# A change to a kernel

A Trainium2 kernel in raw Bass. Each change is traced through the code before it is run; then its result is given, and at the end why.

## The inputs

From the reference program:

~~~python
kernel_name = 'mk_vit_tower_cls_d2_tok_img256_r4_2bd8d9'
~~~

The reference program's inputs, by name, type and shape:

~~~text
x: float32 [4, 64, 64, 64]
cls_tok: float32 [1, 1, 64]
L0_tok_norm_w: float32 [64]
L0_tok_norm_b: float32 [64]
L0_tok_fc_w: float32 [1, 64]
L0_tok_fc_b: float32 [1]
L0_attn_Wqkv: float32 [64, 1536]
L0_attn_bqkv: float32 [1536]
L0_attn_W0: float32 [512, 64]
L0_attn_b0: float32 [64]
L0_ffn_ln1_w: float32 [64]
L0_ffn_ln2_w: float32 [64]
L0_ffn_wq: float32 [64, 64]
L0_ffn_wk: float32 [32, 64]
L0_ffn_wv: float32 [32, 64]
L0_ffn_wo: float32 [64, 64]
L0_ffn_router_w: float32 [8, 64]
L0_ffn_w1: float32 [8, 170, 64]
L0_ffn_w2: float32 [8, 64, 170]
L0_ffn_w3: float32 [8, 170, 64]
L1_attn_eig_vals: float32 [24]
L1_attn_eig_vecs: float32 [512, 24]
L1_attn_m_u: float32 [64, 64, 3]
L1_attn_m_phi: float32 [1536, 64]
L1_attn_m_y: float32 [64, 2, 64]
L1_ffn_w1s: float32 [255, 64]
L1_ffn_b1s: float32 [255]
L1_ffn_w2s: float32 [255, 64, 64]
L1_ffn_b2s: float32 [255, 64]
~~~

## The kernel

This version passes the check below. Parts that the changes do not touch are left out, as marked.

~~~python
from contextlib import ExitStack
import numpy as np
import concourse.bass as bass
from concourse import mybir
ALU = mybir.AluOpType
ACT = mybir.ActivationFunctionType
AX = mybir.AxisListType
F32 = mybir.dt.float32
I32 = mybir.dt.int32
U32 = mybir.dt.uint32
BF16 = mybir.dt.bfloat16
B, D, N = 4, 64, 2049
# ... lines 13 to 21 left out
    before = (p[:, None] < p[None, :]) * 1.0
# ... lines 23 to 31 left out
        self.eng, self.sem, self.n = eng, sem, 0
# ... lines 33 to 43 left out
    def sb(self, name, shape, dt=F32):
        return self.ctx.enter_context(self.nc.sbuf_tensor(f"{self.stage}_{name}", shape, dt))
    def ps(self, name, shape, dt=F32):
        return self.ctx.enter_context(self.nc.psum_tensor(f"{self.stage}_{name}", shape, dt))
    def sem(self, name):
        self.sems.append(self.nc.alloc_semaphore(f"{self.stage}_{name}"))
        return self.sems[-1]
def stage_select(nc, x, cls_tok, norm_w, norm_b, fc_w, fc_b, consts, h_out, padded):
    NB = NTOK // 128
    with ExitStack() as ctx:
# ... lines 54 to 59 left out
        C = r.sb("C", [128, 8 * 128])
        vec = r.sb("vec", [128, 8])
        G = r.sb("G", [128, 2])
        S = r.sb("S", [128, 128])
# ... lines 64 to 77 left out
        T = r.sb("T", [128, 1], I32)
# ... lines 79 to 93 left out
        loaded = r.sem("loaded")
# ... lines 95 to 97 left out
        turned = r.sem("turned")
        turned_out = r.sem("turned_out")
# ... lines 100 to 103 left out
        dch = r.sem("dch")
# ... lines 105 to 116 left out
        stored = r.sem("stored")
# ... lines 118 to 125 left out
        xv = x.rearrange("b d h w -> b d (h w)")
        NCH = 2 * NTOK // 512
        flat = lambda t: t[:, :, :].rearrange("p g n -> p (g n)")
        NLOAD = 16 * (4 + 1 + 10)
        with nc.Block() as block:
# ... lines 131 to 237 left out
            def _(dve):
# ... lines 239 to 322 left out
                for k in range(2 * NB):
# ... lines 324 to 326 left out
                    dve.wait_ge(packed[1], k + 1)
                    if k >= 1:
                        dve.wait_ge(placed[1], k)
# ... lines 330 to 336 stand in the diff
    AHEAD = 3
    HALVES = [(0, 6), (6, NC)]
    with ExitStack() as ctx:
        r = Room(nc, ctx, name)
        T = [r.sb(f"T{k}", [128, WN]) for k in range(1 + len(kinds))]
# ... lines 342 to 345 left out
        eps = r.sb("eps", [128, len(kinds)])
        pS = r.ps("pS", [128, 8, 512])
        loaded = [r.sem(f"loaded{j}") for j in range(PARTS)]
        small_loaded = r.sem("small_loaded")
        padded = r.sem("padded")
        summed = r.sem("summed")
# ... lines 352 to 356 left out
        stored = r.sem("stored")
# ... lines 358 to 369 left out
        cols = [(PW * j, min(PW * (j + 1), 2 * N)) for j in range(PARTS)]
# ... lines 371 to 376 left out
        with nc.Block() as block:
            @block.sync
            def _(sp):
                for j, (c0, c1) in enumerate(cols):
                    for side in range(2):
                        sp.dma_start(T[0][64 * side:64 * side + 64, c0:c1], h_in[:, 2 * side * N + c0:2 * side * N + c1]).then_inc(loaded[j], 16)
                    if j == 0:
                        sp.dma_start(mean[:, :], consts[:, 128 * MEAN64:128 * MEAN64 + 128]).then_inc(small_loaded, 16)
# ... lines 385 to 390 stand in the diff
                        for side in range(2):
                            e = c1 + out.shape[1] - B * N if side == 1 and j == PARTS - 1 else c1
                            sp.dma_start(out[:, 2 * side * N + c0:2 * side * N + e], T[k + 1][64 * side:64 * side + 64, c0:e]).then_inc(stored, 16)
                sp.wait_ge(stored, 32 * PARTS * len(outs))
            @block.tensor
            def _(pe):
                pe.wait_ge(small_loaded, 16 * NL)
                pe.wait_ge(padded, 1)
                for n, (what, k, c) in enumerate(order):
                    if n >= 8:
                        was, wk, wc = order[n - 8]
                        pe.wait_ge(centred if was == "mean" else log_out, NC * wk + wc + 1)
                    if what == "mean":
                        wait_input(pe, NC * k + c)
                        nc.tensor.matmul(slot(n + 1), mean[:, :], T[k][:, cut(c)], start=True, stop=True).then_inc(summed, 1)
                    else:
                        pe.wait_ge(squared, NC * k + c + 1)
# ... lines 408 to 413 stand in the diff
                    src = T[k]
                    if kinds[k] == "ln":
                        pool.wait_ge(centred, s + 1)
                        src = T[k + 1]
                    if c >= 3:
                        pool.wait_ge(summed, number["var", k, c - 3])
                    elif k > 0:
                        pool.wait_ge(summed, number["var", k - 1, NC - 1])
                    nc.gpsimd.tensor_tensor(SQ[:, c % 3, :], src[:, cut(c)], src[:, cut(c)], ALU.mult).then_inc(squared, 1)
            @block.scalar
            def _(act):
                act.wait_ge(padded, 1)
                for k in range(len(kinds)):
                    for c0, c1 in HALVES:
                        for c in range(c0, c1):
# ... lines 429 to 431 left out
                            act.wait_ge(summed, n)
# ... lines 433 to 437 left out
            def _(dve):
# ... lines 439 to 451 left out
                for s, (k, c) in enumerate(steps):
                    wait_input(dve, s)
                    if kinds[k] == "ln":
                        n = number["mean", k, c]
                        dve.wait_ge(summed, n)
# ... lines 457 to 461 left out
def stage_attn(nc, h_in, xn, wqkv, bqkv, w0, b0, consts, h_out):
    HEADS, HP = 8, 4
    M3 = N // 3
    TT, NT = 121, 17
# ... lines 466 to 468 left out
    PAD = 128
    MH = (M3 + 1) // 2
    SPANS = ((0, MH), (MH, M3 - MH))
    NTURN = B * HP
# ... lines 473 to 481 stand in the diff
        WvT = r.sb("WvT", [128, HP * 3, 65])
        WVO = r.sb("WVO", [65, 3, HP, 128])
        xqk = r.sb("xqk", [128, 2, 2, M3])
        xv = r.sb("xv", [65, 2, PAD + M3 + PAD])
# ... lines 486 to 492 left out
        VW = r.sb("VW", [128, 2, NT, 2, 64])
        WV = r.sb("WV", [128, NT, 2, 64])
        acc = r.sb("acc", [128, NT, 64])
# ... lines 496 to 502 stand in the diff
        Dg = r.sb("Dg", [128, 2, 2 * NT])
        DF = r.sb("DF", [128, 2 * NT, 3])
        EE = r.sb("EE", [128, 2 * NT, 3])
        nM = r.sb("nM", [128, 2 * NT])
        De = r.sb("De", [128, 2 * NT])
        En = r.sb("En", [128, 2 * NT])
# ... lines 509 to 518 stand in the diff
        eye = C[:, 128 * EYE:128 * EYE + 128]
        G = [(g, min(8, NT - g)) for g in range(0, NT, 8)]
        GV = [(g, min(4, NT - g)) for g in range(0, NT, 4)]
        DW = 4 * TT
# ... lines 523 to 546 left out
        def tile_parts(t):
            return [(c, TT * t - M3 * c) for c in range(3) if TT * t < M3 * (c + 1) and TT * (t + 1) > M3 * c]
        def token_runs(g0, n):
            runs = []
            for c in range(3):
                a, b = max(TT * g0, M3 * c), min(TT * (g0 + n), M3 * (c + 1))
                if a < b:
                    runs.append((c, a - M3 * c, b - a, a - TT * g0))
            return runs
        def bank_runs(g0, n):
            return [(4 * o * 128, run) for o in range((n + 3) // 4) for run in token_runs(g0 + 4 * o, min(4, n - 4 * o))]
        with nc.Block() as block:
            @block.sync
# ... lines 560 to 570 stand in the diff
                    for h in range(2):
                        sp.dma_start(W0[64 * h:64 * h + 64, hp, h, :], w0v[hp, h]).then_inc(S["loaded"], 16)
                sp.dma_start(bo[:, :], b0.rearrange("(p a) -> p a", a=1)).then_inc(S["loaded"], 16)
                sp.dma_start(xv[0:64, 0, PAD:PAD + M3], xsv[:, 2, 0, :]).then_inc(S["staged"], 16)
                sp.dma_start(hr[:, :], hv[:, 0, :]).then_inc(S["resid"], 16)
                def swap(turn):
                    par = turn % 2
                    sp.wait_ge(S["side_out"], NPR if turn == 0 else own(turn - 1, DL - 1))
                    sp.wait_ge(S["half_out"], NPR * (turn + 1))
                    for a in range(2):
                        to, of = slice(64 * a, 64 * a + 64), slice(64 - 64 * a, 128 - 64 * a)
                        sp.dma_start(k2[to, par, 0:N], k[of, par, 0:N]).then_inc(S["swapped"], 16)
                        sp.dma_start(q2[to, par, :], q[of, par, :]).then_inc(S["swapped"], 16)
                swap(0)
                for turn in range(NTURN):
                    b, hp = turn // HP, turn % HP
                    if hp == 1 and b > 0:
                        sp.wait_ge(S["y_ready"], len(G) * b)
                        sp.dma_start(ov[:, b - 1, :], Y[:, :]).then_inc(S["stored"], 16)
                        sp.dma_start(hr[:, :], hv[:, b, :]).then_inc(S["resid"], 16)
                    if hp == 0 and b + 1 < B:
                        sp.wait_ge(S["staged"], 80 * (b + 1))
                        if b > 0:
                            sp.wait_ge(S["side_done"], own(turn - 1, NVW - 1))
                        for half in range(2):
                            for kind in range(2):
                                sp.dma_start(xqk[64 * half:64 * half + 64, kind, (b + 1) % 2, :], xsv[:, kind, b + 1, :]).then_inc(S["staged"], 16)
                        sp.dma_start(xv[0:64, (b + 1) % 2, PAD:PAD + M3], xsv[:, 2, b + 1, :]).then_inc(S["staged"], 16)
# ... lines 599 to 604 left out
            def _(pool):
# ... lines 606 to 616 left out
                    nc.gpsimd.tensor_tensor(pr[:, 0:N], q[:, par, :], k[:, par, 0:N], ALU.mult).then_inc(S["prod_ready"], 1)
                    nc.gpsimd.tensor_tensor(ql[:, 2:4], halves[:, 0:2], q[:, par, N - 1:N].to_broadcast((128, 2)), ALU.mult).then_inc(S["prod_ready"], 1)
                def gather(turn):
# ... lines 620 to 623 left out
                    nc.gpsimd.tensor_tensor(WV[0:TT, :, :, :].rearrange("p t h o -> p (t h) o"),
                                            VW[0:TT, par, :, :, :].rearrange("p t h o -> p (t h) o"), wide, ALU.mult).then_inc(S["gathered"], 1)
                    pool.wait_ge(S["gathered"], turn * 3 + 1)
                    if hp == 0:
                        if b > 0:
                            pool.wait_ge(S["turned"], len(G) * b)
                        nc.gpsimd.tensor_tensor(acc[0:TT, :, :], WV[0:TT, :, 0, :], WV[0:TT, :, 1, :], ALU.add).then_inc(S["gathered"], 2)
                    else:
                        nc.gpsimd.tensor_tensor(WV[0:TT, :, 0, :], WV[0:TT, :, 0, :], WV[0:TT, :, 1, :], ALU.add).then_inc(S["gathered"], 1)
                        pool.wait_ge(S["gathered"], turn * 3 + 2)
                        nc.gpsimd.tensor_tensor(acc[0:TT, :, :], acc[0:TT, :, :], WV[0:TT, :, 0, :], ALU.add).then_inc(S["gathered"], 1)
                    pool.wait_ge(S["gathered"], turn * 3 + 3)
# ... lines 636 to 642 left out
            @block.tensor
            def _(pe):
                pe.wait_ge(S["w_loaded"], 64)
                pe.wait_ge(S["permuted"], HP * 3 + HP)
                for hp in range(HP):
                    ins = nc.tensor.transpose(ring[:, 1, 4 * hp:4 * hp + 3], Bp[:, hp, :, :].rearrange("c h q -> c (h q)"), eye[0:3, 0:3])
                ins.then_inc(S["wt_turned"], 1)
                pe.wait_ge(S["staged"], 64)
                def slot_free(kind, turn, n):
                    i = number[kind, turn, n] - 4
                    if i >= 0:
                        kind, turn, n = jobs[i]
                        if kind == "score":
                            pe.wait_ge(S["exp_done"], turn * PER + n + 1)
                        elif kind == "side":
                            pe.wait_ge(S["side_out"], own(turn, n))
                            if NVW <= n < DL:
                                pe.wait_ge(S["half_out"], NPR * (turn + 1) + n - NVW + 1)
                        else:
                            pe.wait_ge(S["y_ready"], len(G) * turn + n + 1)
                def project(turn, i, pP):
# ... lines 664 to 669 left out
                    ins.then_inc(S["side_done"], 1)
                for i in range(NPR):
                    if i >= 1:
                        pe.wait_ge(S["side_out"], i)
                        pe.wait_ge(S["half_out"], i)
# ... lines 675 to 734 left out
                for turn in range(NTURN):
                    b, hp, par = turn // HP, turn % HP, turn % 2
                    pe.wait_ge(S["swapped"], 64 * (turn + 1))
                    for n in range(PER):
# ... lines 739 to 741 left out
                        lo, hi = (k, k2) if h == 0 else (k2, k)
# ... lines 743 to 754 left out
            def _(act):
# ... lines 756 to 765 left out
                def piece_out(turn, i, pP):
                    hp, par, c = turn % HP, turn % 2, i // 2
                    cols = slice(M3 * c, M3 * c + MH)
# ... lines 769 to 784 left out
                def side(turn, j):
# ... lines 786 to 804 left out
                    else:
                        rows = pP[0:TT, 0:512].rearrange("p (i g x) -> p g i x", g=4, x=32)
                        by_tile = lambda t: t.rearrange("p (g i h) -> p g i h", g=4, i=4)
                        nc.scalar.copy(by_tile(Dg[0:TT, par, 0:2 * NT - 2]), rows[:, :, :, 0:2])
                        nc.scalar.activation(by_tile(NM[0:TT, par, 0:2 * NT - 2, 2]), rows[:, :, :, 2:4], ACT.Copy, scale=-1.0).then_inc(S["side_out"], 1)
                def weights(turn):
# ... lines 811 to 827 left out
            def _(dve):
# ... lines 829 to 840 left out
                def piece_half(turn, i, pP):
                    hp, par, c = turn % HP, turn % 2, i // 2
                    cols = slice(M3 * c + MH, M3 * c + M3)
# ... lines 844 to 847 left out
                        nc.vector.tensor_scalar(k[:, par, cols], pP[:, 512:512 + M3 - MH], bT[:, hp, c:c + 1], None, ALU.add).then_inc(S["half_out"], 1)
# ... lines 849 to 855 left out
                    nc.vector.tensor_reduce(nM[0:TT, :], NM[0:TT, par, :, :], AX.X, ALU.min).then_inc(S["joined"], 1)
# ... lines 857 to 859 left out
                    nc.vector.tensor_tensor(De[0:TT, :], nM[0:TT, :], Dg[0:TT, par, :], ALU.add).then_inc(S["diff_ready"], 1)
# ... lines 861 to 863 left out
                    nc.vector.tensor_tensor(EE[0:TT, :, :], EE[0:TT, :, :], SS[0:TT, par, :, :], ALU.mult).then_inc(S["joined"], 1)
                    dve.wait_ge(S["joined"], turn * 4 + 2)
                    nc.vector.tensor_reduce(den[0:TT, :], EE[0:TT, :, :], AX.X, ALU.add).then_inc(S["joined"], 1)
# ... lines 867 to 871 left out
                    nc.vector.tensor_tensor(at[0:TT, :], En[0:TT, :], den[0:TT, :], ALU.mult).then_inc(S["at_ready"], 1)
                def add_residual(b, j):
# ... lines 874 to 880 left out
                    for bank, (c, m, w, o) in bank_runs(t0, nt):
                        cols = slice(3 * m + c, 3 * (m + w - 1) + c + 1, 3)
# ... lines 883 to 905 left out
                dve.wait_ge(S["max_ready"], NTURN * PER)
# ... lines 907 to 911 left out
def rope_tables():
# ... lines 913 to 918 left out
    sin[:, :hd // 2] *= -1
    out = np.zeros((2, QT_N * QT_T, 6, hd), np.float32)
    for k, tab in enumerate((cos, sin)):
# ... lines 922 to 928 stand in the diff
    NG = len(GR)
    NU = B * NG
    GW = 4 * T
# ... lines 932 to 934 left out
    for u in range(NU):
        g0, k = GR[u % NG]
        P1 += [(u, h, t, kg, min(4, t + 1 - 4 * kg)) for t in range(g0, g0 + k) for h in range(H) for kg in range(t // 4 + 1)]
# ... lines 938 to 959 left out
    for n, (u, s, t0, k) in enumerate(P2):
# ... lines 961 to 964 left out
        if H * (n + 1) == last2[u]:
            over = at + 2 * pace * H * (0.25 + 0.00085 * T * k)
            steps += [(over + 0.1, "sums", u, 0), (over + 1.5, "spread", u, 0), (over + 4.0, "output", u, 0)]
    for u in range(NU):
        steps.append((begun1[u] - 15.0, "project", u, 0))
        steps += [(begun1[u] - 6.0 + 0.8 * j, "turn", u, j) for j in range(6)]
        steps += [(ended1[u] + 0.1, "split", u, 0), (ended1[u] + 2.0, "rows", u, 0)]
    steps = [(kind, n, j) for _, kind, n, j in sorted(steps, key=lambda step: step[0])]
    jobs = [step for step in steps if step[0] in ("project", "turn", "maximum", "rows", "scores", "spread", "output")]
    number = {step: i for i, step in enumerate(jobs)}
    BANKS = 7
# ... lines 976 to 990 stand in the diff
        RA = r.sb("RA", [T, 4, 96])
        RB = r.sb("RB", [T, 4, 96])
        RO = r.sb("RO", [T, 4, 96])
# ... lines 994 to 1020 stand in the diff
            return x[:, b * N + T * g0:b * N + T * g0 + w], w
        def bank(*step):
            return ring[:, number[step] % BANKS, :]
        def taken(eng, *step):
            i = number[step] - BANKS
            if i >= 0:
                kind, u, j = jobs[i]
                if kind == "project":
                    eng.wait_ge(S["v_out"], u + 1)
                elif kind == "turn":
                    eng.wait_ge(S["turned_out"], 6 * u + j + 1)
                elif kind == "maximum":
                    eng.wait_ge(S["maxed"], u + 1)
                elif kind == "scores":
                    eng.wait_ge(S["exped"], H * u + j + 1)
                elif kind == "rows":
                    eng.wait_ge(S["m_out"], u + 1)
                elif kind == "spread":
                    eng.wait_ge(S["y_scaled"], u + 1)
                else:
                    eng.wait_ge(S["x_ready"], u + 1)
# ... lines 1042 to 1051 stand in the diff
                    x, w = part(xr, u)
                    sp.dma_start(xs[:, u % 3, 0:w], x).then_inc(xs_loaded[u % 3], 16)
                def plain(u):
                    if u >= 2:
                        sp.wait_ge(S["x_ready"], u - 1)
                    x, w = part(xl, u)
# ... lines 1058 to 1066 stand in the diff
                    if kind == "project" and u + 3 < NU:
                        tokens(u + 3)
                    if kind == "output":
                        x, w = part(x_out, u)
                        sp.wait_ge(S["x_ready"], u + 1)
                        sp.dma_start(x, XO[:, u % 2, 0:w]).then_inc(stored[u % 2], 16)
                        if u + 2 < NU:
                            plain(u + 2)
                sp.wait_ge(stored[0], 16 * ((NU + 1) // 2))
# ... lines 1076 to 1094 stand in the diff
                        pool.wait_ge(S["parted"], u + 1)
                        if u >= 2:
                            pool.wait_ge(S["turned"], 6 * (u - 1))
                        for i in range(6):
                            ins = nc.gpsimd.tensor_copy(TK[:, u % 2, 0:k, :, 16 * i:16 * i + 16],
                                                        PB[:, u % 2, KP[i], 0:k, 64:96].rearrange("p t (h d) -> p t h d", h=KV))
                        ins.then_inc(S["k_copied"], 1)
            @block.tensor
            def _(pe):
                pe.wait_ge(S["loaded"], NLOAD)
                pe.wait_ge(S["init"], NI)
                nc.tensor.transpose(ring[0:64, 0, 0:128], wall[:, :], C[:, 0:128])
                nc.tensor.transpose(ring[:, 1, 0:64], woin[:, :, :].rearrange("o h d -> o (h d)"), C[0:64, 0:64]).then_inc(S["wts_turned"], 1)
                pe.wait_ge(S["wts_out"], 4)
# ... lines 1109 to 1175 left out
                        nc.tensor.matmul(bank(kind, n, h)[:, 0:T * k], sel[:, :], YT[:, u % 2, 0:T * k], start=True, stop=True).then_inc(S["spread"], 1)
# ... lines 1177 to 1180 left out
                        nc.tensor.matmul(bank(kind, n, h)[0:64, 0:T * k], woT[:, :], YF[:, u % 2, 0:T * k], start=True, stop=True).then_inc(S["y_mixed"], 1)
# ... lines 1182 to 1225 left out
            def _(dve):
# ... lines 1227 to 1237 left out
                for kind, n, h in steps:
# ... lines 1239 to 1259 left out
                        nc.vector.tensor_tensor(pb[:, 2], R1[:, 0:k, :], pb[:, 1], ALU.subtract).then_inc(S["parted"], 1)
# ... lines 1261 to 1277 left out
                        nc.vector.tensor_copy(tm[:, :, :, 2], nm[:, 0:k, :]).then_inc(S["m_split"], 1)
# ... lines 1279 to 1288 left out
                    elif kind == "sums":
                        u, k = n, GR[n % NG][1]
                        dve.wait_ge(S["weighted"], last2[u])
                        if u >= 2:
                            dve.wait_ge(S["spread"], u - 1)
                            dve.wait_ge(S["y_scaled"], u - 1)
                        nc.vector.tensor_copy(YT[:, u % 2, 0:T * k], pA[:, 0:T * k]).then_inc(S["sums_out"], 1)
                    elif kind == "spread":
                        u, k = n, GR[n % NG][1]
                        dve.wait_ge(S["spread"], u + 1)
                        dve.wait_ge(S["sums_out"], u + 1)
                        if u >= 2:
                            dve.wait_ge(S["y_mixed"], u - 1)
                        ch(nc.vector.reciprocal(rec[:, 0:T * k], bank(kind, n, h)[:, 0:T * k]))
                        nc.vector.tensor_tensor(YF[:, u % 2, 0:T * k], YT[:, u % 2, 0:T * k], rec[:, 0:T * k], ALU.mult).then_inc(S["y_scaled"], 1)
                        dve.wait_ge(S["y_scaled"], u + 1)
                    elif kind == "output":
                        u, k = n, GR[n % NG][1]
                        w = part(xl, u)[1]
                        dve.wait_ge(S["y_mixed"], u + 1)
                        dve.wait_ge(xl_loaded[u % 2], 16 * (u // 2 + 1))
                        if u >= 2:
                            dve.wait_ge(stored[u % 2], 16 * (u // 2))
                        nc.vector.tensor_tensor(XO[:, u % 2, 0:w], bank(kind, n, h)[0:64, 0:w], xlb[:, u % 2, 0:w], ALU.add).then_inc(S["x_ready"], 1)
MT, MK = 121, 4
# ... lines 1314 to 1320 stand in the diff
    SD = MC // 2
    TAIL = 170 - 128
# ... lines 1323 to 1331 stand in the diff
        rev = r.sb("rev", [128, E])
        fs = r.sb("fs", [128, NTOT])
        P = r.sb("P", [MT, NT, E])
        Q = r.sb("Q", [MT, NT, E])
        F1 = r.sb("F1", [MT, NT, E])
        F2 = r.sb("F2", [MT, NT, E])
        mx = r.sb("mx", [MT, NT])
        wt = r.sb("wt", [MT, NT, E])
        wT = r.sb("wT", [128, 5, MT])
        xw = r.sb("xw", [128, 3, MK, E, MT])
        sg = r.sb("sg", [128, 3, MC])
        hh = r.sb("hh", [128, 4, MC])
        hx = r.sb("hx", [128, 2, 2, SD])
        hs = r.sb("hs", [128, 2, SD])
        out = r.sb("out", [128, 2, SD])
# ... lines 1347 to 1355 stand in the diff
        logits = lambda half: po[0:MT, half, 0:E * HT].rearrange("p (t e) -> p t e", e=E)
# ... lines 1357 to 1388 stand in the diff
                    if i >= 2:
                        sp.wait_ge(S["summed"], i - 1)
                    for s, rows in enumerate((lo, hi)):
                        sp.dma_start(hx[rows, i % 2, 0, :], hv[i, s]).then_inc(hx_loaded[i % 2], 16)
                        sp.dma_start(hx[rows, i % 2, 1, :], xv[i, s]).then_inc(hx_loaded[i % 2], 16)
                def spread(i):
                    if i >= 3:
                        sp.wait_ge(S["up3"], gates_done(NG * (i - 2)))
                    row = wd[MK * E * i:MK * E * (i + 1), :].rearrange("(a k e) j -> a k e j", a=1, e=E)
                    sp.dma_start(xw[hi, i % 3, :, :, :], row.to_broadcast((64, MK, E, MT))).then_inc(wb_loaded[i % 3], 16)
                for i in range(2):
                    residual(i)
                sp.wait_ge(S["wt_out"], 2)
                sp.dma_start(wd[0:512, :].rearrange("(b r) j -> r b j", b=4), wT[:, 0:4, :]).then_inc(S["wd_stored"], 16)
                sp.dma_start(wd[512:544, :], wT[0:32, 4, :]).then_inc(S["wd_stored"], 16)
                sp.wait_ge(S["wd_stored"], 32)
                for i in range(3):
                    spread(i)
                for i in range(NCHUNK):
                    sp.wait_ge(S["out_ready"], i + 1)
                    for s, rows in enumerate((lo, hi)):
                        sp.dma_start(ov[i, s], out[rows, i % 2, :]).then_inc(stored[i % 2], 16)
                    if i + 3 < NCHUNK:
                        spread(i + 3)
                    if i + 2 < NCHUNK:
                        residual(i + 2)
                sp.wait_ge(stored[0], 32 * ((NCHUNK + 1) // 2))
# ... lines 1416 to 1423 stand in the diff
                    pool.wait_ge(wb_loaded[i % 3], 16 * (i // 3 + 1))
                    if i > 0:
                        pool.wait_ge(S["summed"], i)
                    x = fs[hi, MC * i:MC * i + MC].rearrange("p (k a j) -> p k a j", k=MK, a=1).to_broadcast((64, MK, E, MT))
                    nc.gpsimd.tensor_tensor(xw[hi, i % 3, :, :, :], xw[hi, i % 3, :, :, :], x, ALU.mult).then_inc(S["xw_ready"], 1)
                    pool.wait_ge(hx_loaded[i % 2], 64 * (i // 2 + 1))
                    pool.wait_ge(S["xw_ready"], i + 1)
                    if i >= 2:
                        pool.wait_ge(S["out_ready"], i - 1)
                    nc.gpsimd.tensor_tensor(hs[:, i % 2, :], hx[:, i % 2, 0, :], hx[:, i % 2, 1, :], ALU.add).then_inc(S["summed"], 1)
            @block.tensor
            def _(pe):
                pe.wait_ge(S["loaded"], 48)
                nc.tensor.transpose(p3[:, 2, 0:E], rin[:, :, :].rearrange("e a d -> e (a d)"), C[0:E, 0:E]).then_inc(S["w_turned"], 1)
                pe.wait_ge(S["w_out"], 1)
                pe.wait_ge(S["fa_loaded"], 32)
                for t in range(HT):
                    for half, rows in enumerate((lo, hi)):
                        T = HT * half + t
                        nc.tensor.matmul(logits(half)[:, t, :], fs[rows, MT * T:MT * T + MT], RW[rows, :],
                                         start=True, stop=True).then_inc(S["routed"], 1)
# ... lines 1445 to 1470 left out
                        nc.tensor.matmul(p1[cols, n % 3, 0:MC], W13[lo, g, cols], fs[lo, MC * i:MC * i + MC], start=True, stop=True).then_inc(S["up1"], 1)
                        nc.tensor.matmul(p3[cols, n % 3, 0:MC], W13[hi, g, cols], xw[hi, i % 3, :, e, :], start=True, stop=True).then_inc(S["up3"], 1)
# ... lines 1473 to 1549 left out
                nc.vector.tensor_tensor(wt[:, :, :], P[:, :, :], over(mx[:, :]), ALU.mult).then_inc(S["wt_ready"], 1)
# ... lines 1551 to 1555 left out
                    nc.vector.tensor_tensor(out[:, i % 2, :], po[:, i % 2, 0:SD], hs[:, i % 2, :], ALU.add).then_inc(S["out_ready"], 1)
# ... lines 1557 to 1562 left out
                    nc.vector.tensor_tensor(hh[:, n % 4, :], sg[:, n % 3, :], p3[:, n % 3, 0:MC], ALU.mult).then_inc(S["hid_ready"], 1)
# ... lines 1564 to 1580 left out
def stage_stu(nc, u, h_in, eig_vals, eig_vecs, m_u, m_phi, m_y, tables, by_freq, consts, h_out):
    K, NP, NT, BL = 24, 2, 16, 128
# ... lines 1583 to 1585 left out
    TAIL = N - 1
# ... lines 1587 to 1593 left out
    with ExitStack() as ctx:
# ... lines 1595 to 1636 left out
        S = {n: r.sem(n) for n in names}
        NINIT, NSMALL = 9, 12
# ... lines 1639 to 1671 left out
        with nc.Block() as block:
# ... lines 1673 to 1711 left out
            def _(pool):
                n = 0
                def first(ins):
                    nonlocal n
                    n += 1
                    ins.then_inc(S["init"], 1)
                    pool.wait_ge(S["init"], n)
# ... lines 1719 to 1925 left out
            def _(dve):
# ... lines 1927 to 1935 left out
                scaled = lambda out, i, cols, sign: nc.vector.tensor_scalar(out, pP[:, i, cols], lam[:, 2:3], sign, ALU.mult, ALU.mult).then_inc(S["v_out"], 1)
                every, but_first, first = slice(0, 512), slice(1, 512), slice(0, 1)
# ... lines 1938 to 2036 left out
def stage_tree(nc, xn, h_in, w1s, b1s, w2s, b2s, pidx, consts, sorted_x, by_token, out):
    NT = MK * NCHUNK
    G0 = GROUPS - 1
    PBASE = [sum(2 ** (2 * j + 1) for j in range(k)) for k in range(PAIRS)]
    with ExitStack() as ctx:
        r = Room(nc, ctx, "tree")
        C = r.sb("C", [128, 8 * 128])
# ... lines 2044 to 2077 left out
        half = r.sb("half", [128, 4, 64])
# ... lines 2079 to 2092 left out
        S = {n: r.sem(n) for n in names}
        last = lambda a: a.rearrange("p (k a) -> p k a", a=1)
        NINIT, NLOAD = 9, 16 * 5
# ... lines 2096 to 2099 left out
        real = lambda c: min(MC, B * N - MC * c)
        with nc.Block() as block:
            @block.sync
            def _(sp):
# ... lines 2104 to 2109 left out
                w2v, b2v = w2s.rearrange("n d o -> d n o"), b2s.rearrange("(a n) o -> a n o", a=1)
# ... lines 2111 to 2191 left out
                nc.tensor.transpose(pX[0:64, 0, 128:255], win[0:127, 1, :], C[0:127, 0:127]).then_inc(S["w_turned"], 1)
# ... lines 2193 to 2253 left out
            def _(act):
# ... lines 2255 to 2274 left out
                with act.Fori(0, NLOOP) as i:
                    def turned_out(j):
# ... lines 2277 to 2297 left out
            def _(dve):
                dve.sem_inc(S["a_scaled"], 2)
                dve.sem_inc(S["both_added"], 2)
                dve.sem_inc(S["y_ready"], TG + 1)
# ... lines 2302 to 2373 left out
                with dve.Fori(0, NLOOP) as i:
                    for j in range(2 * TG):
# ... lines 2376 to 2395 left out
                        nc.vector.tensor_tensor(yt[:, q, j % TG, :], pair[:, 0, :], pair[:, 1, :], ALU.add).then_inc(S["y_ready"], 1)
# ... lines 2397 to 2399 left out
def vit_tower(nc, a, out):
    def scratch(name, shape):
        return nc.dram_tensor(name, shape, F32).ap()
    h0, h1, h2, h3 = (scratch(f"h{k}", (D, NTOT)) for k in range(4))
    x_att, x_ln, x_rms, x_mid, x_moe, x_stu, x_tree = (
        scratch(n, (D, NTOT)) for n in "x_att x_ln x_rms x_mid x_moe x_stu x_tree".split())
    by_freq = scratch("by_freq", (512, 20, 128))
    sorted_x = scratch("sorted_x", (SLOT_TILES * ST, PAYLOAD))
    by_token = scratch("by_token", (YROWS, 64))
    route_weights = scratch("route_weights", (8 * MK * NCHUNK, MT))
    real = lambda t: t[:, 0:B * N]
# ... lines 2411 to 2422 stand in the diff
    stage_norm(nc, "n5", real(h3), [x_tree], c, ["ln"], [])
    stage_tree(nc, x_tree, real(h3), a["L1_ffn_w1s"], a["L1_ffn_b1s"], a["L1_ffn_w2s"], a["L1_ffn_b2s"], a["tile_numbers"], c,
               sorted_x, by_token, out)
def kernel(**inputs):
# ... lines 2427 to 2431 left out
    arrays["consts"] = shape_constants()
    arrays["rope"] = rope_tables()
# ... lines 2434 to 2442 left out
~~~

## The check

Each version is built for the chip and then run in the instruction-level simulator with its race detector on. The run must end, and the outputs must be finite and agree with the reference within bounds. A version can fail by a data race, a semaphore race, a deadlock, NaN or inf, wrong values, a read of memory that it has not written, or a refusal by the build. The simulator fills memory that was never written with NaN and refuses most reads of bytes that still belong to an earlier tile. The race detector takes semaphore waits and drains, with what follows from them, as order. Queue order serves between TensorE's matmuls and transposes, except in the row-tile case below; on another engine it does not order a compute instruction's write after an earlier compute instruction's read, whatever the distance. It also counts as data races, when nothing orders them, two engines on one PSUM bank and 32-partition quadrant, reads included; two matmuls from different row tiles of one tiling mode into one bank and quadrant; and two Pool instructions in which different Q7 cores both read or both write the same 16 partitions, the cores being counted from each operand's start partition. A wait on an engine's compute instruction covers its earlier compute instructions. Most reads of SBUF or PSUM bytes last written under another tensor's name are refused, padding included.

## Change 1, to the kernel above

~~~diff
--- before.py
+++ after.py
@@ -330,7 +330,7 @@
                     nc.vector.tensor_copy(HS[64:128, bass.ds(off, 128)], block_out(1, k)).then_inc(placed[1], 1)
 WN = 33 * 128
 CH = 384
-def stage_norm(nc, name, h_in, outs, consts, kinds, weights):
+def stage_norm(nc, name, h_in, outs, consts, kinds, weights, next_loads=None, next_fills=None):
     NC = WN // CH
     PARTS = 6
     PW = 2 * CH
@@ -385,6 +385,8 @@
                         for i, wt in enumerate(weights):
                             for side in range(2):
                                 sp.dma_start(w[64 * side:64 * side + 64, i:i + 1], wt.rearrange("(p a) -> p a", a=1)).then_inc(small_loaded, 16)
+                if next_loads:
+                    next_loads(sp)
                 for k, out in enumerate(outs):
                     for j, (c0, c1) in enumerate(cols):
                         sp.wait_ge(scaled, NC * k + min(2 * j + 2, NC))
@@ -408,6 +410,8 @@
                         nc.tensor.matmul(slot(n + 1), mean[:, :], SQ[:, c % 3, :], start=True, stop=True).then_inc(summed, 1)
             @block.gpsimd
             def _(pool):
+                if next_fills:
+                    next_fills(pool)
                 pool.wait_ge(padded, 1)
                 for s, (k, c) in enumerate(steps):
                     wait_input(pool, s)
@@ -473,9 +477,20 @@
     with ExitStack() as ctx:
         r = Room(nc, ctx, "att")
         W = r.sb("W", [128, 3 * 512])
+        Brow = r.sb("Brow", [3, 512])
+        C = r.sb("C", [128, 8 * 128])
+        names = ("loaded w_loaded zeroed_dve zeroed_pool permuted wt_turned wt_out mixed mixed_out staged side_done side_out half_out swapped "
+                 "prod_ready scores_ready max_ready exp_done joined diff_ready weights_ready at_ready gathered turned y_ready "
+                 "resid stored").split()
+        S = {n: r.sem(n) for n in names}
+        def early_loads(sp):
+            for half in range(2):
+                sp.dma_start(W[64 * half:64 * half + 64, :], wqkv).then_inc(S["w_loaded"], 16)
+            sp.dma_start(Brow[:, :], bqkv.rearrange("(c n) -> c n", c=3)).then_inc(S["w_loaded"], 16)
+            sp.dma_start(C[:, :], consts).then_inc(S["w_loaded"], 16)
+        stage_norm(nc, "n0", h_in, [xn], consts, ["ln"], [], next_loads=early_loads)
         Wp = r.sb("Wp", [128, HP, 3, 2, 64])
         W0 = r.sb("W0", [128, HP, 2, 64])
-        Brow = r.sb("Brow", [3, 512])
         Bp = r.sb("Bp", [3, HP, 2, 64])
         bT = r.sb("bT", [128, HP, 3])
         bq = r.sb("bq", [128, HP, 3])
@@ -496,7 +511,6 @@
         hr = r.sb("hr", [64, N])
         Y = r.sb("Y", [64, N])
         bo = r.sb("bo", [64, 1])
-        C = r.sb("C", [128, 8 * 128])
         halves = r.sb("halves", [128, 4])
         NM = r.sb("NM", [128, 2, 2 * NT, 3])
         SS = r.sb("SS", [128, 2, 2 * NT, 3])
@@ -509,10 +523,6 @@
         den = r.sb("den", [128, 2 * NT])
         at = r.sb("at", [128, 2 * NT])
         ring = r.ps("ring", [128, 4, CK])
-        names = ("loaded w_loaded zeroed_dve zeroed_pool permuted wt_turned wt_out mixed mixed_out staged side_done side_out half_out swapped "
-                 "prod_ready scores_ready max_ready exp_done joined diff_ready weights_ready at_ready gathered turned y_ready "
-                 "resid stored").split()
-        S = {n: r.sem(n) for n in names}
         xsv = xn.rearrange("d (s b m) -> d s b m", s=3, b=B)
         hv = h_in.rearrange("d (b n) -> d b n", b=B)
         ov = h_out.rearrange("d (b n) -> d b n", b=B)
@@ -560,11 +570,8 @@
             def _(sp):
                 for half in range(2):
                     p = slice(64 * half, 64 * half + 64)
-                    sp.dma_start(W[p, :], wqkv).then_inc(S["w_loaded"], 16)
                     for kind in range(2):
                         sp.dma_start(xqk[p, kind, 0, :], xsv[:, kind, 0, :]).then_inc(S["staged"], 16)
-                sp.dma_start(Brow[:, :], bqkv.rearrange("(c n) -> c n", c=3)).then_inc(S["w_loaded"], 16)
-                sp.dma_start(C[:, :], consts).then_inc(S["w_loaded"], 16)
                 w0v = w0.rearrange("(q hp h) o -> hp h q o", hp=HP, h=2)
                 sp.wait_ge(S["zeroed_dve"], 2)
                 for hp in range(HP):
@@ -922,7 +929,7 @@
         out[k, :N, :4] = tab[:, None, :] * np.float32(0.25)
         out[k, :N, 4:] = tab[:, None, :]
     return np.ascontiguousarray(out.reshape(2, QT_N, QT_T, 96).transpose(2, 0, 1, 3).reshape(QT_T, 2 * QT_N * 96))
-def stage_gqa(nc, xl, xr, wq, wk, wv, wo, rope, consts, x_out):
+def stage_gqa(nc, h_in, norm_w, xl, xr, wq, wk, wv, wo, rope, consts, x_out):
     T, NT, HD, H, KV = QT_T, QT_N, 16, 4, 2
     NPAD = T * NT
     GR = [(g, min(4, NT - g)) for g in range(0, NT, 4)]
@@ -976,15 +983,43 @@
     with ExitStack() as ctx:
         r = Room(nc, ctx, "gqa")
         C = r.sb("C", [128, 8 * 128])
+        wall = r.sb("wall", [128, 64])
+        woin = r.sb("woin", [64, H, 32])
+        rt = r.sb("rt", [T, 2, NT, 96])
+        TQ = r.sb("TQ", [T, 2, 4, H, 128], BF16)
+        TK = r.sb("TK", [T, 2, 4, KV, 128], BF16)
+        TM = r.sb("TM", [T, 2, 4, H, 32], BF16)
+        names = ("loaded init wts_turned wts_out projected roped v_out parted q_copied k_copied turned turned_out scored maxed dch "
+                 "m_split m_turned m_out scored_t exped weighted sums_out spread y_scaled y_mixed x_ready").split()
+        S = {n: r.sem(n) for n in names}
+        NI, NLOAD = 5, 16 * 6
+        def early_fills(pool):
+            tk = TK[:, :, :, :, :].rearrange("p a t h k -> p (a t h) k")
+            nc.gpsimd.memset(woin[:, :, :], 0.0).then_inc(S["init"], 1)
+            pool.wait_ge(S["init"], 1)
+            nc.gpsimd.memset(TQ[:, :, :, :, :].rearrange("p a t h k -> p (a t h) k")[:, :, 96:128], 0.0).then_inc(S["init"], 1)
+            pool.wait_ge(S["init"], 2)
+            nc.gpsimd.memset(tk[:, :, 96:99], 1.0).then_inc(S["init"], 1)
+            pool.wait_ge(S["init"], 3)
+            nc.gpsimd.memset(tk[:, :, 99:128], 0.0).then_inc(S["init"], 1)
+            pool.wait_ge(S["init"], 4)
+            nc.gpsimd.memset(TM[:, :, :, :, :], 0.0).then_inc(S["init"], 1)
+            pool.wait_ge(S["init"], NI)
+        def early_loads(sp):
+            sp.dma_start(C[:, :], consts).then_inc(S["loaded"], 16)
+            sp.dma_start(wall[0:64, :], wq).then_inc(S["loaded"], 16)
+            sp.dma_start(wall[64:96, :], wk).then_inc(S["loaded"], 16)
+            sp.dma_start(wall[96:128, :], wv).then_inc(S["loaded"], 16)
+            sp.wait_ge(S["init"], 1)
+            sp.dma_start(woin[:, :, 0:16], wo.rearrange("o (h d) -> o h d", h=H)).then_inc(S["loaded"], 16)
+            sp.dma_start(rt[:, :, :, :].rearrange("p a t k -> p (a t k)"), rope).then_inc(S["loaded"], 16)
+        stage_norm(nc, "n1", h_in, [xl, xr], consts, ["ln", "rms"], [norm_w], next_loads=early_loads, next_fills=early_fills)
         eyeb = r.sb("eyeb", [128, 128], BF16)
         maskb = r.sb("maskb", [128, 2, 128], BF16)
-        wall = r.sb("wall", [128, 64])
-        woin = r.sb("woin", [64, H, 32])
         wT = r.sb("wT", [64, 128])
         woT = r.sb("woT", [128, 64])
         pick = r.sb("pick", [128, 1])
         sel = r.sb("sel", [128, 128])
-        rt = r.sb("rt", [T, 2, NT, 96])
         xs = r.sb("xs", [64, 3, GW])
         xlb = r.sb("xlb", [64, 2, GW])
         XO = r.sb("XO", [64, 2, GW])
@@ -994,27 +1029,20 @@
         R1 = r.sb("R1", [T, 4, 96])
         PB = r.sb("PB", [T, 2, 3, 4, 96], BF16)
         V1 = r.sb("V1", [T, 2, NT, KV, 32])
-        TQ = r.sb("TQ", [T, 2, 4, H, 128], BF16)
-        TK = r.sb("TK", [T, 2, 4, KV, 128], BF16)
         QS = r.sb("QS", [128, 2, H, NPAD], BF16)
         KS = r.sb("KS", [128, 2, KV, NPAD], BF16)
         NM = r.sb("NM", [T, 2, H, 4, NG])
         nm = r.sb("nm", [T, 4, H])
         nr = r.sb("nr", [T, 4, H])
-        TM = r.sb("TM", [T, 2, 4, H, 32], BF16)
         PT = r.sb("PT", [T, QUADS * H, GW])
         YT = r.sb("YT", [128, 2, GW])
         rec = r.sb("rec", [128, GW])
         YF = r.sb("YF", [128, 2, GW])
         ring = r.ps("ring", [128, BANKS, 512])
         pA = r.ps("pA", [128, 512])
-        names = ("loaded init wts_turned wts_out projected roped v_out parted q_copied k_copied turned turned_out scored maxed dch "
-                 "m_split m_turned m_out scored_t exped weighted sums_out spread y_scaled y_mixed x_ready").split()
-        S = {n: r.sem(n) for n in names}
         xs_loaded = [r.sem(f"xs_loaded{k}") for k in range(3)]
         xl_loaded = [r.sem(f"xl_loaded{k}") for k in range(2)]
         stored = [r.sem(f"stored{k}") for k in range(2)]
-        NI, NLOAD = 5, 16 * 6
         def part(x, u):
             b, (g0, k) = u // NG, GR[u % NG]
             w = min(T * (g0 + k), N) - T * g0
@@ -1042,10 +1070,6 @@
         with nc.Block() as block:
             @block.sync
             def _(sp):
-                sp.dma_start(C[:, :], consts).then_inc(S["loaded"], 16)
-                sp.dma_start(wall[0:64, :], wq).then_inc(S["loaded"], 16)
-                sp.dma_start(wall[64:96, :], wk).then_inc(S["loaded"], 16)
-                sp.dma_start(wall[96:128, :], wv).then_inc(S["loaded"], 16)
                 def tokens(u):
                     if u >= 3:
                         sp.wait_ge(S["projected"], u - 2)
@@ -1058,9 +1082,6 @@
                     sp.dma_start(xlb[:, u % 2, 0:w], x).then_inc(xl_loaded[u % 2], 16)
                 for u in range(3):
                     tokens(u)
-                sp.dma_start(rt[:, :, :, :].rearrange("p a t k -> p (a t k)"), rope).then_inc(S["loaded"], 16)
-                sp.wait_ge(S["init"], 1)
-                sp.dma_start(woin[:, :, 0:16], wo.rearrange("o (h d) -> o h d", h=H)).then_inc(S["loaded"], 16)
                 for u in range(2):
                     plain(u)
                 for kind, u, j in steps:
@@ -1076,19 +1097,6 @@
                 sp.wait_ge(stored[1], 16 * (NU // 2))
             @block.gpsimd
             def _(pool):
-                n = 0
-                def first(ins):
-                    nonlocal n
-                    n += 1
-                    ins.then_inc(S["init"], 1)
-                    pool.wait_ge(S["init"], n)
-                tk = TK[:, :, :, :, :].rearrange("p a t h k -> p (a t h) k")
-                first(nc.gpsimd.memset(woin[:, :, :], 0.0))
-                first(nc.gpsimd.memset(TQ[:, :, :, :, :].rearrange("p a t h k -> p (a t h) k")[:, :, 96:128], 0.0))
-                first(nc.gpsimd.memset(tk[:, :, 96:99], 1.0))
-                first(nc.gpsimd.memset(tk[:, :, 99:128], 0.0))
-                first(nc.gpsimd.memset(TM[:, :, :, :, :], 0.0))
-                assert n == NI
                 for kind, u, j in steps:
                     if kind == "project":
                         k = GR[u % NG][1]
@@ -1314,7 +1322,7 @@
 MC = MT * MK
 NCHUNK = 17
 NTOT = MC * NCHUNK
-def stage_moe(nc, h_in, xp, f, router_w, w1, w2, w3, wd, consts, h_out):
+def stage_moe(nc, h_in, xp, norm_w, f, router_w, w1, w2, w3, wd, consts, h_out):
     E, NPAIR, NG = 8, 4, 12
     NT = MK * NCHUNK
     HT = NT // 2
@@ -1323,9 +1331,35 @@
     with ExitStack() as ctx:
         r = Room(nc, ctx, "moe")
         C = r.sb("C", [128, 8 * 128])
+        rin = r.sb("rin", [E, 2, 64])
         in13 = r.sb("in13", [128, NPAIR, 3, 128])
         in2 = r.sb("in2", [128, 2, 3, 128])
-        rin = r.sb("rin", [E, 2, 64])
+        names = ("loaded w_loaded fa_loaded fb_loaded zeroed w_turned w_out routed dch exp_in exp_out wt_ready wt_turned wt_out "
+                 "wd_stored xw_ready up1 up3 silu_done hid_ready down_done summed out_ready").split()
+        S = {n: r.sem(n) for n in names}
+        lo, hi = slice(0, 64), slice(64, 128)
+        def early_fills(pool):
+            nc.gpsimd.memset(in13[:, :, 1, :], 0.0).then_inc(S["zeroed"], 1)
+            nc.gpsimd.memset(in2[:, :, 1, :], 0.0).then_inc(S["zeroed"], 1)
+        def early_loads(sp):
+            sp.dma_start(C[:, :], consts).then_inc(S["loaded"], 16)
+            for a in range(2):
+                sp.dma_start(rin[:, a, :], router_w).then_inc(S["loaded"], 16)
+            sp.wait_ge(S["zeroed"], 2)
+            for k, w in enumerate((w1, w3)):
+                wv = w.rearrange("(p two) h d -> two h p d", two=2)
+                cols = slice(64 * k, 64 * k + 64)
+                sp.dma_start(in13[:, :, 0, cols], wv[0][0:128]).then_inc(S["w_loaded"], 16)
+                sp.dma_start(in13[:, :, 2, cols], wv[1][0:128]).then_inc(S["w_loaded"], 16)
+                sp.dma_start(in13[0:TAIL, :, 1, cols], wv[0][128:170]).then_inc(S["w_loaded"], 16)
+                sp.dma_start(in13[64:64 + TAIL, :, 1, cols], wv[1][128:170]).then_inc(S["w_loaded"], 16)
+            w2v = w2.rearrange("(q p two) d h -> q two d p h", p=2, two=2)
+            for q, rows in enumerate((lo, hi)):
+                sp.dma_start(in2[rows, :, 0, :], w2v[q, 0][:, :, 0:128]).then_inc(S["w_loaded"], 16)
+                sp.dma_start(in2[rows, :, 2, :], w2v[q, 1][:, :, 0:128]).then_inc(S["w_loaded"], 16)
+                sp.dma_start(in2[rows, :, 1, 0:TAIL], w2v[q, 0][:, :, 128:170]).then_inc(S["w_loaded"], 16)
+                sp.dma_start(in2[rows, :, 1, 64:64 + TAIL], w2v[q, 1][:, :, 128:170]).then_inc(S["w_loaded"], 16)
+        stage_norm(nc, "n3", xp[:, 0:B * N], [f], consts, ["rms"], [norm_w], next_loads=early_loads, next_fills=early_fills)
         W13 = r.sb("W13", [128, NG, 128])
         W2 = r.sb("W2", [128, 6, 128])
         RW = r.sb("RW", [128, E])
@@ -1347,9 +1381,6 @@
         p1 = r.ps("p1", [128, 3, 512])
         p3 = r.ps("p3", [128, 3, 512])
         po = r.ps("po", [128, 2, 512])
-        names = ("loaded w_loaded fa_loaded fb_loaded zeroed w_turned w_out routed dch exp_in exp_out wt_ready wt_turned wt_out "
-                 "wd_stored xw_ready up1 up3 silu_done hid_ready down_done summed out_ready").split()
-        S = {n: r.sem(n) for n in names}
         wb_loaded = [r.sem(f"wb_loaded{k}") for k in range(3)]
         hx_loaded = [r.sem(f"hx_loaded{k}") for k in range(2)]
         stored = [r.sem(f"stored{k}") for k in range(2)]
@@ -1357,32 +1388,14 @@
         hv = h_in.rearrange("d (c s t) -> c s d t", s=2, t=SD)
         xv = xp.rearrange("d (c s t) -> c s d t", s=2, t=SD)
         ov = h_out.rearrange("d (c s t) -> c s d t", s=2, t=SD)
-        lo, hi = slice(0, 64), slice(64, 128)
         half_cols = (slice(0, MT * HT), slice(MT * HT, NTOT))
         def gates_done(n):
             return n + n // 3 + (1 if n % 3 == 2 else 0)
         with nc.Block() as block:
             @block.sync
             def _(sp):
-                sp.dma_start(C[:, :], consts).then_inc(S["loaded"], 16)
-                for a in range(2):
-                    sp.dma_start(rin[:, a, :], router_w).then_inc(S["loaded"], 16)
                 sp.dma_start(fs[lo, half_cols[0]], f[:, half_cols[0]]).then_inc(S["fa_loaded"], 16)
                 sp.dma_start(fs[hi, half_cols[1]], f[:, half_cols[1]]).then_inc(S["fa_loaded"], 16)
-                sp.wait_ge(S["zeroed"], 2)
-                for k, w in enumerate((w1, w3)):
-                    wv = w.rearrange("(p two) h d -> two h p d", two=2)
-                    cols = slice(64 * k, 64 * k + 64)
-                    sp.dma_start(in13[:, :, 0, cols], wv[0][0:128]).then_inc(S["w_loaded"], 16)
-                    sp.dma_start(in13[:, :, 2, cols], wv[1][0:128]).then_inc(S["w_loaded"], 16)
-                    sp.dma_start(in13[0:TAIL, :, 1, cols], wv[0][128:170]).then_inc(S["w_loaded"], 16)
-                    sp.dma_start(in13[64:64 + TAIL, :, 1, cols], wv[1][128:170]).then_inc(S["w_loaded"], 16)
-                w2v = w2.rearrange("(q p two) d h -> q two d p h", p=2, two=2)
-                for q, rows in enumerate((lo, hi)):
-                    sp.dma_start(in2[rows, :, 0, :], w2v[q, 0][:, :, 0:128]).then_inc(S["w_loaded"], 16)
-                    sp.dma_start(in2[rows, :, 2, :], w2v[q, 1][:, :, 0:128]).then_inc(S["w_loaded"], 16)
-                    sp.dma_start(in2[rows, :, 1, 0:TAIL], w2v[q, 0][:, :, 128:170]).then_inc(S["w_loaded"], 16)
-                    sp.dma_start(in2[rows, :, 1, 64:64 + TAIL], w2v[q, 1][:, :, 128:170]).then_inc(S["w_loaded"], 16)
                 sp.dma_start(fs[hi, half_cols[0]], f[:, half_cols[0]]).then_inc(S["fb_loaded"], 16)
                 sp.dma_start(fs[lo, half_cols[1]], f[:, half_cols[1]]).then_inc(S["fb_loaded"], 16)
                 def residual(i):
@@ -1416,8 +1429,6 @@
                 sp.wait_ge(stored[1], 32 * (NCHUNK // 2))
             @block.gpsimd
             def _(pool):
-                nc.gpsimd.memset(in13[:, :, 1, :], 0.0).then_inc(S["zeroed"], 1)
-                nc.gpsimd.memset(in2[:, :, 1, :], 0.0).then_inc(S["zeroed"], 1)
                 pool.wait_ge(S["fa_loaded"], 32)
                 pool.wait_ge(S["fb_loaded"], 32)
                 for i in range(NCHUNK):
@@ -2411,12 +2422,9 @@
     c = a["consts"]
     stage_select(nc, a["x"], a["cls_tok"], a["L0_tok_norm_w"], a["L0_tok_norm_b"], a["L0_tok_fc_w"], a["L0_tok_fc_b"],
                  c, real(h0), [h1, x_mid])
-    stage_norm(nc, "n0", real(h0), [real(x_att)], c, ["ln"], [])
     stage_attn(nc, real(h0), real(x_att), a["L0_attn_Wqkv"], a["L0_attn_bqkv"], a["L0_attn_W0"], a["L0_attn_b0"], c, real(h1))
-    stage_norm(nc, "n1", real(h1), [real(x_ln), real(x_rms)], c, ["ln", "rms"], [a["L0_ffn_ln1_w"]])
-    stage_gqa(nc, real(x_ln), real(x_rms), a["L0_ffn_wq"], a["L0_ffn_wk"], a["L0_ffn_wv"], a["L0_ffn_wo"], a["rope"], c, real(x_mid))
-    stage_norm(nc, "n3", real(x_mid), [x_moe], c, ["rms"], [a["L0_ffn_ln2_w"]])
-    stage_moe(nc, h1, x_mid, x_moe, a["L0_ffn_router_w"], a["L0_ffn_w1"], a["L0_ffn_w2"], a["L0_ffn_w3"], route_weights, c, h2)
+    stage_gqa(nc, real(h1), a["L0_ffn_ln1_w"], real(x_ln), real(x_rms), a["L0_ffn_wq"], a["L0_ffn_wk"], a["L0_ffn_wv"], a["L0_ffn_wo"], a["rope"], c, real(x_mid))
+    stage_moe(nc, h1, x_mid, a["L0_ffn_ln2_w"], x_moe, a["L0_ffn_router_w"], a["L0_ffn_w1"], a["L0_ffn_w2"], a["L0_ffn_w3"], route_weights, c, h2)
     stage_norm(nc, "n4", real(h2), [real(x_stu)], c, ["ln"], [])
     stage_stu(nc, real(x_stu), real(h2), a["L1_attn_eig_vals"], a["L1_attn_eig_vecs"], a["L1_attn_m_u"], a["L1_attn_m_phi"],
               a["L1_attn_m_y"], a["dft"], by_freq, c, real(h3))
~~~

### Trace

1. Hunks in order.
- `stage_norm` gains `next_loads` and `next_fills`. `next_loads(sp)` runs after norm's input and small loads and before its store loop. `next_fills(pool)` runs before `pool.wait_ge(padded, 1)`.
- `stage_attn`: `Brow`, `C` and `S` move up beside `W`. Norm n0 is called inside the attention ExitStack, and the four `w_loaded` DMAs go into it.
- `stage_gqa`: new arguments `h_in, norm_w`. `wall`, `woin`, `rt`, `TQ`, `TK`, `TM`, `S`, `NI` and `NLOAD` move up. Five Pool memsets and six `loaded` DMAs move into n1.
- `stage_moe`: new argument `norm_w`. `rin`, `S`, `lo` and `hi` move up. Two memsets, three `loaded` DMAs and sixteen `w_loaded` DMAs move into n3.
- `vit_tower`: three norm calls vanish and the call arguments change.

2. Arguments. n0 was `real(h0)` to `real(x_att)`; now it is `h_in`, `[xn]`, from a call with `real(h0), real(x_att)`: the same. n1 was `real(h1)` to `[real(x_ln), real(x_rms)]` with `L0_ffn_ln1_w`; the new call passes exactly these in the order `h_in, norm_w, xl, xr`. n3 read `real(x_mid)` and wrote full-width `x_moe`; now it reads `xp[:, 0:B * N]` with `xp` = `x_mid`, and writes `[f]`. Since `f` is still the unsliced tensor, `e = c1 + out.shape[1] - B * N` still stores the tail up to NTOT. The moe signature order `h_in, xp, norm_w, f, router_w` matches `h1, x_mid, ln2_w, x_moe, router_w`. Each norm still runs after the stage that makes its input and before the block that reads its output.

3. PSUM. Norm takes `pS` [128, 8, 512] fp32, 8 × 2048 = 16384 bytes, all eight banks. Does a consumer stage hold any bank then? In attention `ring` comes after the call; in gqa `ring` and `pA` come after; in moe `p1`, `p3` and `po` come after. Norm's own `with ExitStack()` has ended before each of them, so nothing overlaps.

4. SBUF. The worst norm is n1: three `T` of 4224 × 4 = 16896 bytes, 50688, plus `R` of 16896, `SQ` of about 4608 and small pieces. Held beneath it in gqa: C 4096, wall 256, woin 512, rt 2·17·96·4 = 13056, TQ 8192, TK 4096, TM 2048, about 32 KiB. The sum is far from the limit. In moe, C 4096 + rin 512 + in13 4·3·128·4 = 6144 + in2 3072 lies beneath two `T`. After norm closes, each stage allocates the same set of tensors as before in another order, so its total is unchanged except for any alignment.

5. Do any early bytes lie in norm's space? The early tensors are entered first on the outer stack and stay live, so `T`, `SQ` and `mean` are placed elsewhere. Later tensors such as `Wp`, `eyeb` and `W13` land on norm's bytes. Their first writes come after norm's block, the norm's stores having been awaited by `sp.wait_ge(stored, 32 * PARTS * len(outs))`, and norm-to-stage separation is the Room/Block exit that already served consecutive stages. The Room lines are left out.

6. SP and Pool in n1. SP: six parts of input loads, with the small loads after the first part, then C, wall ×3, then `sp.wait_ge(S["init"], 1)`. Who meets it? Pool's first instruction in the same block, `memset(woin)`, increments `init` to 1 with nothing ahead of it. SP continues to woin, rt and the stores. Pool goes through init 2, 3, 4, 5 with a wait each and then `padded`. No wait in `early_fills` depends on SP, so no cycle forms. `loaded`: 1+3+1+1 = 6, 96 = `NLOAD`. `init` ends at 5 = `NI`.

7. Order of woin: the memset writes the whole tensor and the DMA writes `[:, :, 0:16]`. The DMA is issued after `init` ≥ 1, which is the memset's completion. Is that wait met by anything else? Each following memset is issued only after the previous value was waited for, so value 1 means woin. rt now follows woin in issue; PE waits for the full `NLOAD`, so their order is immaterial. Partial waits on `loaded` in left-out lines, if any, cannot be read.

8. SP in n3: C and rin twice, 48, matching `pe.wait_ge(S["loaded"], 48)`. Then `zeroed` ≥ 2, made by two Pool memsets on disjoint buffers; both increments are needed and each comes from Pool. The in13 and in2 DMAs follow: 2·4 + 2·4 = 16, 256 in all, as before. `TAIL` = 42 is assigned above the call, `lo` and `hi` are assigned above it, and `NPAIR` and `E` too. Slot 1 keeps the zeros outside the 42 rows of each half in in13 and outside the 42 columns of each half in in2, so every row of in13 and in2 has a writer under its own name.

9. Attention: W twice, Brow and C give 64 on `w_loaded`, and PE waits for 64. `bqkv` and `wqkv` are kernel inputs, produced by no stage. The `staged` loads remain in the attention block, after n0. They read `xn`, which n0 writes and whose stores it awaits. Nothing in `early_loads` reads `xn`.

10. Can an early DMA be in flight when norm ends? SP does not wait for `w_loaded` or `loaded` in norm. Such a DMA would finish in the next block. It writes W, C, rt or in13, which norm never touches, and posts to a semaphore of the outer Room. The consumer's wait demands the full 16 per DMA, and the Trainium skill's DMA page says only the full 16 means all data landed. So data order holds across the boundary.

11. Semaphore clearing. Is an outer semaphore cleared when the inner Room exits? `self.sems.append(...)` keeps a list per Room, and `early_loads` increments entries of the outer list. The clear itself stands in left-out lines 33 to 43; with per-Room lists the inner exit touches `n0_…`, `n1_…`, `n3_…` names. A clear over everything would lose `init` = 5 and hang gqa, but no printed line does that. The names differ by stage prefix, and gqa's 26 + 7 with norm's dozen or so are under the 256 on the core, of which some are reserved.

12. New Pool neighbours. Behind the in2 memset comes norm's `SQ` product, reading `T`: disjoint bytes, and start partition 0 on both, so each Q7 core keeps its own 16 partitions. In gqa the TM memset is waited for by `pool.wait_ge(S["init"], NI)`. `woin` [64, …], TQ and TK [121-row] start at partition 0 as well.

13. Do the early fills overwrite something still being read? Their bytes were used by the stage before, which has exited; formerly the norm's own DMAs touched such bytes at this same point. The DRAM side reads only weights, `rope` and `consts`.

14. Leftover names. The removed gqa `n`, `nonlocal n` and `tk` have no printed use in its Pool loop. The removed moe `w2v` and `wv` have none in the remaining SP code; `xv`, `hv` and `ov` remain. In attention `S` is defined before the nested call, and `half` and `p` still serve the `xqk` loads.

15. Weighing. Counts, arguments, lifetimes and PSUM nesting agree. The riskiest new access is the weight DMAs in flight over norm's end; the full-count waits `pe.wait_ge(S["w_loaded"], 64)` and `pe.wait_ge(S["loaded"], NLOAD)` close it. The residue is the unprinted Room clear. The forecast is a pass.

Verdict before the run: it passes the check (chance of passing: 88 in 100).

### Result

The version failed with a semaphore race.

~~~text
SemaphoreRace: SP (I-3695) increments semaphore 109:att_staged from 64 to 80 and is not ordered after PE (I-4043)'s wait for it >= 64, which can be met by SP (I-3681) (incremented it to 16), SP (I-3682) (incremented it to 32), SP (I-3683) (incremented it to 48), SP (I-3684) (incremented it to 64) and also by SP (I-3682) (incremented it to 32), SP (I-3683) (incremented it to 48), SP (I-3684) (incremented it to 64) and this update: on hardware the wait may pass after either.
~~~

## Trying a fix

Step 9 left `staged` at "remain in the attention block" and did not order its increments. The four `xqk` loads (I-3681 to I-3684) bring `att_staged` to 64, and SP's `xv` load (I-3695) brings it to 80. PE's `pe.wait_ge(S["staged"], 64)` is also met by three `xqk` loads plus the `xv` load, with I-3681 missing. SP waits only for `zeroed_dve` between them, and sharing its queue does not order their increments of `staged` for PE's wait. The change moved the W, Brow and C loads into n0, so `w_loaded` no longer holds PE behind loads issued beside `xqk`; likely this exposed the weak order. The race is gone if the increment to 80 follows PE's wait or all four counted increments. A wait by SP for 64 right before the `xv` load supplies the second, keeps the early loads and serves every reader of `staged`. Later batches already wait for `80 * (b + 1)` before their first load.

~~~diff
--- before.py
+++ after.py
@@ -579,4 +579,5 @@
                         sp.dma_start(W0[64 * h:64 * h + 64, hp, h, :], w0v[hp, h]).then_inc(S["loaded"], 16)
                 sp.dma_start(bo[:, :], b0.rearrange("(p a) -> p a", a=1)).then_inc(S["loaded"], 16)
+                sp.wait_ge(S["staged"], 64)
                 sp.dma_start(xv[0:64, 0, PAD:PAD + M3], xsv[:, 2, 0, :]).then_inc(S["staged"], 16)
                 sp.dma_start(hr[:, :], hv[:, 0, :]).then_inc(S["resid"], 16)
~~~

The `xv` load is now issued only after all four `xqk` increments, so it cannot stand in for one of them at PE's wait for 64. The counts stay at 64 and 80, no memory is added, and the four loads precede the new wait on SP, so no cycle arises. What remains is a left-out partial wait, on `loaded` in gqa or on `w_loaded` in moe, whose increments the same move exposed and which this race may hide. Chance of passing: 77 in 100.

The patched version passed the check.

The run confirms that SP's wait for 64 before the `xv` load removes the race; the patched version was not run on a chip. It cures the fault and keeps all early loads. SP now issues the `xv` and `hr` loads only after the `xqk` data has landed; `swap(0)` already stood behind PE's projections of that data. "serves every reader of `staged`" guesses at left-out waits: later batches issue `xv` after `xqk` without such a wait. A semaphore of its own for `xv` would be another place.

## Why change 1 failed

For a wait for at least a count, an increment that the wait did not count is safe when it is ordered after that wait or after the increments that the wait counted; it can race only when it is ordered after neither. The `xv` increment was ordered after neither. In the passing kernel `C` was the last load counted by PE's wait on `w_loaded` and stood after all the `xqk` loads on SP. That wait likely covered them too, so that all four had arrived before PE's wait for 64 and `xv` could not replace one of them. The left-out lines and the runs do not settle this part.

A chip could be harmed: the Trainium skill's DMA page says completion is not FIFO per issuing engine, so PE could project from unlanded `xqk` columns (not run).

The trace in hindsight. Step 9 counted 64 on `w_loaded` but never counted `staged` against PE's wait. It took loads left in place to keep their order. The printed code shows five increments for the first batch, 80 in all, against a wait for 64.

Step 10 asked only whether the moved loads themselves land in time. Its full-count argument holds for `w_loaded`; what those loads vouched for about their neighbours was not asked. Step 15 then looked for the residue in the unprinted Room clear, while a wait below its semaphore's first total stood in print. The argument and `init` counts of steps 2 and 6 and the space conclusion of step 4 stand, and the patched version leaves them as they were.

To carry over. When DMA loads move out of an engine's queue, list the loads that stood before them and find each wait that had been covered through the moved ones. Where a fifth load takes a semaphore to 80, a wait for 64 is sound if the fifth increment is ordered after that wait or after the first four increments; failing both, something else must prove that the first four come before the wait.
